# A change to a kernel

A Trainium2 kernel in Tile for eight cores. Each change is traced through the code before it is run; then its result is given, and at the end why.

## The inputs

From the reference program:

~~~python
kernel_name = 'mk_adj_resnorm_d4_adj_256_89f9fb'
~~~

The reference program's inputs, by name, type and shape, before any split over the cores:

~~~text
x: bfloat16 [16, 1024, 256]
adj: bfloat16 [16, 1024, 1024]
L0_gnn_W_q: bfloat16 [256, 256]
L0_gnn_W_k: bfloat16 [256, 256]
L0_gnn_W_v: bfloat16 [256, 256]
L0_gnn_W_e: bfloat16 [8, 1]
L0_gnn_W_o: bfloat16 [256, 256]
L1_gnn_gamma: bfloat16 [256]
L1_gnn_beta: bfloat16 [256]
L1_gnn_W_self: bfloat16 [256, 256]
L1_gnn_W_neigh: bfloat16 [256, 256]
L2_gnn_W_rel: bfloat16 [256, 256]
L2_gnn_b_rel: bfloat16 [256]
L2_gnn_W_root: bfloat16 [256, 256]
L2_gnn_ln_gamma: bfloat16 [256]
L2_gnn_ln_beta: bfloat16 [256]
L3_gnn_eps: bfloat16 [1]
L3_gnn_W1: bfloat16 [256, 512]
L3_gnn_b1: bfloat16 [512]
L3_gnn_W2: bfloat16 [512, 256]
L3_gnn_b2: bfloat16 [256]
~~~

## The kernel

This version passes the check below.

~~~python
from collections import deque
from contextlib import ExitStack
import concourse.bass as bass
from concourse import mybir
from concourse.masks import make_identity
BF = mybir.dt.bfloat16
F32 = mybir.dt.float32
I32 = mybir.dt.int32
ACT = mybir.ActivationFunctionType
ALU = mybir.AluOpType
PSUM = bass.MemoryType.PSUM
BIG = 1e30
EPS = 1e-5
NB, T, D, H, HD = 2, 8, 256, 8, 32
IB = 256
DVE_HEADS = ((3,), (1, 3))
def input_shard_spec():
    ax = ("core_a", "core_b", "hbm")
    return {"x": (ax, None, None), "adj": (ax, None, None)}
def kernel(tc, ins, outs):
    with ExitStack() as es:
        _body(tc, tc.nc, ins, outs, es)
def _body(tc, nc, ins, outs, es):
    nc.scalar.preload_act_table_set("natural_log_exp_and_others")
    const = es.enter_context(tc.tile_pool(name="const", bufs=1))
    sb = es.enter_context(tc.tile_pool(name="sb", bufs=2))
    small = es.enter_context(tc.tile_pool(name="small", bufs=4))
    ps_ = es.enter_context(tc.tile_pool(name="ps", bufs=1, space=PSUM))
    def bank(shape, dt, tag="mm"):
        return ps_.tile(shape, dt, name=tag, tag=tag, bufs={"sc": 5, "mm": 2, "acc": 1}[tag])
    xnat = [const.tile([128, T, D], BF, name=f"x0_{b}") for b in range(NB)]
    nat = {}
    def load_x(b):
        nc.sync.dma_start(out=xnat[b][:], in_=ins["x"][b].rearrange("(p t) f -> p t f", t=T))
    def load_adj(b, c):
        nat[b, c] = sb.tile([128, 2, 1024], BF, name="nat", tag="nat", bufs=3)
        nc.sync.dma_start(out=nat[b, c][:], in_=ins["adj"][b].rearrange("(p t) j -> p t j", t=T)[:, 2 * c : 2 * c + 2, :])
    def load_w(name, kt, cols, eng):
        w = const.tile([128, kt, cols], BF, name="w_" + name)
        eng.dma_start(out=w[:], in_=ins[name].rearrange("(k p) o -> p k o", p=128))
        return w
    load_x(0)
    wk, wq, wv = (load_w("L0_gnn_W_" + c, 2, D, nc.scalar) for c in "kqv")
    load_adj(0, 0)
    we_b = const.tile([128, H], BF, name="we_b")
    nc.gpsimd.dma_start(out=we_b[:], in_=ins["L0_gnn_W_e"].rearrange("h o -> (o h)").partition_broadcast(128))
    ident = const.tile([128, 128], BF, name="ident")
    make_identity(nc, ident[:])
    load_adj(0, 1)
    wo = load_w("L0_gnn_W_o", 2, D, nc.sync)
    load_adj(0, 2)
    load_adj(0, 3)
    ones = const.tile([128, 1], BF, name="ones")
    nc.vector.memset(ones[:], 1.0)
    eps_t = const.tile([128, 1], F32, name="eps_t")
    nc.vector.memset(eps_t[:], EPS)
    vx = [const.tile([128, T, H, HD + 1], BF, name=f"vx{b}") for b in range(NB)]
    for b in range(NB):
        nc.gpsimd.memset(vx[b][:, :, :, HD : HD + 1], 1.0)
    wef = const.tile([128, H], F32, name="wef")
    neg = const.tile([128, H], F32, name="neg")
    sgn = const.tile([128, H], F32, name="sgn")
    negi = const.tile([1, H], I32, name="negi")
    diag = const.tile([128, H, 128], BF, name="diag")
    nc.vector.tensor_copy(out=wef[:], in_=we_b[:])
    nc.vector.tensor_scalar(out=neg[:], in0=wef[:], scalar1=0.0, scalar2=None, op0=ALU.is_lt)
    nc.vector.tensor_copy(out=negi[:], in_=neg[0:1, :])
    nc.vector.tensor_scalar(out=sgn[:], in0=neg[:], scalar1=-2.0, scalar2=1.0, op0=ALU.mult, op1=ALU.add)
    nc.vector.tensor_tensor(out=wef[:], in0=wef[:], in1=sgn[:], op=ALU.mult)
    nc.vector.tensor_scalar(out=wef[:], in0=wef[:], scalar1=1e-20, scalar2=None, op0=ALU.max)
    nc.vector.tensor_tensor(out=wef[:], in0=wef[:], in1=sgn[:], op=ALU.mult)
    wT = {}
    def w_transpose(nm, w, eng):
        ps = bank([128, 2, D], BF, "sc")
        for kt in range(2):
            for ot in range(2):
                nc.tensor.transpose(ps[:, kt, ot * 128 : (ot + 1) * 128], w[:, ot, kt * 128 : (kt + 1) * 128], ident[:])
        wT[nm] = const.tile([128, 2, D], BF, name=f"wT{nm}")
        eng(out=wT[nm][:], in_=ps[:])
    adjT = [const.tile([128, T, 1024], BF, name=f"adjT{b}") for b in range(NB)]
    qT = [const.tile([128, 2, 1024], BF, name=f"qT{b}") for b in range(NB)]
    kT = [const.tile([128, 2, 1024], BF, name=f"kT{b}") for b in range(NB)]
    s_in = [const.tile([128, T], F32, name=f"s_in{b}") for b in range(NB)]
    s_out = [const.tile([128, T], F32, name=f"s_out{b}") for b in range(NB)]
    apn = {}
    xT = [None] * NB
    def cp(e, out, in_):
        (nc.scalar.copy if e == "A" else nc.vector.tensor_copy)(out=out, in_=in_)
    def x_transpose(b, tag, e):
        xT[b] = sb.tile([128, 2, 1024], BF, name="xT", tag="xT", bufs=1)
        for f in range(2):
            ps = bank([128, 1024], BF, tag)
            for t in range(T):
                nc.tensor.transpose(ps[:, t * 128 : (t + 1) * 128], xnat[b][:, t, f * 128 : (f + 1) * 128], ident[:])
            cp(e[f], xT[b][:, f, :], ps[:])
    def proj(b, nm, hg, ih, tag, e):
        dst = (qT if nm == "q" else kT)[b]
        ps = bank([128, 512], F32, tag)
        sl = slice(ih * 512, (ih + 1) * 512)
        for k in range(2):
            nc.tensor.matmul(ps[:], wT[nm][:, k, hg * 128 : (hg + 1) * 128], xT[b][:, k, sl], start=(k == 0), stop=(k == 1))
        if nm == "k":
            cp(e, dst[:, hg, sl], ps[:])
        elif e == "A":
            nc.scalar.mul(out=dst[:, hg, sl], in_=ps[:], mul=HD**-0.5)
        else:
            nc.vector.tensor_scalar(out=dst[:, hg, sl], in0=ps[:], scalar1=HD**-0.5, scalar2=None, op0=ALU.mult)
    def vproj(b, j2, tag, e):
        ps = bank([128, 2, D], F32, tag)
        for u in range(2):
            for k in range(2):
                jt = j2 * 2 + u
                nc.tensor.matmul(ps[:, u, :], xT[b][:, k, jt * 128 : (jt + 1) * 128], wT["v"][:, k, :], start=(k == 0), stop=(k == 1))
        for u in range(2):
            cp(e, vx[b][:, j2 * 2 + u, :, 0:HD], ps[:, u, :].rearrange("p (h d) -> p h d", d=HD))
    def adj_tile(b, c, u, tag, e, pool_an):
        if u == 0:
            apn[b, c] = sb.tile([128, 2, T, IB], BF, name="apn", tag="apn", bufs=2)
        ps = bank([128, T, 128], BF, tag)
        for tj in range(T):
            nc.tensor.transpose(ps[:, tj, :], nat[b, c][:, u, bass.DynSlice(tj, 128, T)], ident[:])
        t = 2 * c + u
        cs = slice(t * 128, (t + 1) * 128)
        us = slice(u * 128, (u + 1) * 128)
        cp(e, adjT[b][:, :, cs], ps[:])
        m = sb.tile([128, T, 128], BF, name="msk", tag="msk", bufs=2)
        nc.vector.tensor_scalar(out=m[:], in0=adjT[b][:, :, cs], scalar1=0.0, scalar2=-BIG, op0=ALU.is_equal, op1=ALU.mult)
        nc.vector.tensor_tensor(out=apn[b, c][:, 0, :, us], in0=adjT[b][:, :, cs], in1=m[:], op=ALU.add)
        (nc.gpsimd if pool_an else nc.vector).tensor_tensor(out=apn[b, c][:, 1, :, us], in0=adjT[b][:, :, cs], in1=m[:], op=ALU.subtract)
    def degrees(b, c):
        ps = bank([128, T + 2], F32, "mm")
        n = 0
        for tj in range(T):
            for u in range(2):
                nc.tensor.matmul(ps[:, tj : tj + 1], nat[b, c][:, u, bass.DynSlice(tj, 128, T)], ones[:], start=(n == 0), stop=False, skip_group_check=True)
                n += 1
        for u in range(2):
            for jt in range(T):
                nc.tensor.matmul(ps[:, T + u : T + u + 1], adjT[b][:, jt, (2 * c + u) * 128 : (2 * c + u + 1) * 128], ones[:], start=False, stop=(n == 31), skip_group_check=True)
                n += 1
        if c == 0:
            nc.vector.tensor_copy(out=s_out[b][:], in_=ps[:, 0:T])
        else:
            nc.vector.tensor_tensor(out=s_out[b][:], in0=ps[:, 0:T], in1=s_out[b][:], op=ALU.add)
        inv_sqrt(s_in[b][:, 2 * c : 2 * c + 2], ps[:, T : T + 2], 1.0, 2)
    def inv_sqrt(dst, src, sg, n):
        z = small.tile([128, n], F32, name="z", tag=f"z{n}")
        nc.vector.tensor_scalar(out=z[:], in0=src, scalar1=0.0, scalar2=None, op0=ALU.is_equal)
        nc.vector.tensor_tensor(out=dst, in0=src, in1=z[:], op=ALU.add)
        nc.scalar.activation(out=dst, in_=dst, func=ACT.Ln)
        nc.scalar.activation(out=dst, in_=dst, func=ACT.Exp, scale=-0.5)
        nc.vector.tensor_scalar(out=z[:], in0=z[:], scalar1=-sg, scalar2=sg, op0=ALU.mult, op1=ALU.add)
        nc.vector.tensor_tensor(out=dst, in0=dst, in1=z[:], op=ALU.mult)
    att = {}
    rs = [const.tile([128, 4, 2, 2, 4], F32, name=f"rs{b}") for b in range(NB)]
    def attention(b):
        pend = []
        def av(ib, hg, jp, ps, acc):
            for r in range(4):
                for u in range(2):
                    for it in range(2):
                        first = jp == 0 and u == 0 and r == 0 and it == 0
                        last = jp == 3 and u == 1 and r == 3 and it == 1
                        nc.tensor.matmul(acc[:, it, r, :], ps[r][:, u, it * 128 : (it + 1) * 128], vx[b][:, jp * 2 + u, hg * 4 + r, :],
                                         start=first, stop=last, skip_group_check=True)
            if jp == 3:
                w = rs[b][:, ib, hg, :, :]
                nc.vector.reciprocal(out=w, in_=acc[:, :, :, HD])
                nc.vector.tensor_tensor(out=att[b, ib][:, :, hg * 128 : (hg + 1) * 128].rearrange("p t (h d) -> p t h d", d=HD),
                                        in0=acc[:, :, :, 0:HD], in1=w.unsqueeze(3).to_broadcast([128, 2, 4, HD]), op=ALU.mult)
        for ib in range(4):
            isl = slice(ib * IB, (ib + 1) * IB)
            att[b, ib] = sb.tile([128, 2, D], BF, name="att", tag="att", bufs=3)
            for hg in range(2):
                acc = None
                for jp in range(4):
                    j0 = jp * 2
                    sc = [bank([128, 2, IB], F32, "sc") for _ in range(4)]
                    for u in range(2):
                        for r in range(4):
                            nc.tensor.matmul(sc[r][:, u, :], kT[b][32 * r : 32 * r + 32, hg, (j0 + u) * 128 : (j0 + u + 1) * 128],
                                             qT[b][32 * r : 32 * r + 32, hg, isl], start=(u == 0), stop=False, tile_position=(32 * r, 0), skip_group_check=True)
                    ps = []
                    for r in range(4):
                        h = hg * 4 + r
                        if r in DVE_HEADS[b]:
                            nc.vector.scalar_tensor_tensor(out=sc[r][:], in0=apn[b, ib][:, bass.ds(sel_dve[h], 1), j0 : j0 + 2, :].rearrange("p o j i -> p (o j) i"),
                                                           scalar=wef[:, h : h + 1], in1=sc[r][:], op0=ALU.mult, op1=ALU.add)
                        else:
                            nc.tensor.matmul(sc[r][:], diag[:, h, :], apn[b, ib][:, bass.ds(sel_pe[h], 1), j0 : j0 + 2, :].rearrange("p o j i -> p (o j) i"),
                                             start=False, stop=True, skip_group_check=True)
                    for r in range(4):
                        p = sb.tile([128, 2, IB], BF, name="P", tag="P", bufs=6)
                        nc.scalar.activation(out=p[:], in_=sc[r][:], func=ACT.Exp)
                        ps.append(p)
                    if pend:
                        av(*pend.pop())
                    if jp == 0:
                        acc = bank([128, 2, 4, HD + 1], F32, "acc")
                    pend.append((ib, hg, jp, ps, acc))
                    yield
            if ib == 3:
                av(*pend.pop())
                yield
    def ln(y, xo, xh=None, act=True):
        st = small.tile([128, 2, 6], F32, name="st", tag="st")
        mv = small.tile([128, 2, 2], F32, name="mv", tag="mv")
        rstd = small.tile([128, 2], F32, name="rstd", tag="rstd")
        nmr = small.tile([128, 2], F32, name="nmr", tag="nmr")
        for u in range(2):
            nc.vector.bn_stats(out=st[:, u, :], in_=y[:, u, :])
            nc.vector.bn_aggr(out=mv[:, u, :], in_=st[:, u, :])
        nc.scalar.activation(out=rstd[:], in_=mv[:, :, 1], func=ACT.Ln, bias=eps_t[:])
        nc.scalar.activation(out=rstd[:], in_=rstd[:], func=ACT.Exp, scale=-0.5)
        nc.vector.scalar_tensor_tensor(out=nmr[:], in0=mv[:, :, 0], scalar=-1.0, in1=rstd[:], op0=ALU.mult, op1=ALU.mult)
        for u in range(2):
            if act:
                nc.scalar.activation(out=xo[:, u, :], in_=y[:, u, :], func=ACT.Identity, scale=rstd[:, u : u + 1], bias=nmr[:, u : u + 1])
            else:
                nc.vector.tensor_scalar(out=xo[:, u, :], in0=y[:, u, :], scalar1=rstd[:, u : u + 1], scalar2=nmr[:, u : u + 1], op0=ALU.mult, op1=ALU.add)
        if xh is not None:
            r2 = small.tile([128, 2], F32, name="r2", tag="r2")
            nc.vector.tensor_tensor(out=r2[:], in0=rstd[:], in1=rstd[:], op=ALU.mult)
            nc.vector.tensor_tensor(out=r2[:], in0=r2[:], in1=mv[:, :, 1], op=ALU.mult)
            nc.scalar.activation(out=r2[:], in_=r2[:], func=ACT.Ln, bias=eps_t[:])
            nc.scalar.activation(out=r2[:], in_=r2[:], func=ACT.Exp, scale=-0.5)
            for u in range(2):
                nc.vector.tensor_scalar(out=xh[:, u, :], in0=xo[:, u, :], scalar1=r2[:, u : u + 1], scalar2=None, op0=ALU.mult)
    class Lazy(dict):
        def __init__(self, tag, shape, bufs):
            self.tag, self.shape, self.bufs = tag, shape, bufs
        def __missing__(self, b):
            self[b] = sb.tile(self.shape, BF, name=self.tag, tag=self.tag, bufs=self.bufs)
            return self[b]
    x1 = x2 = x3 = xo4 = Lazy("xs", [128, T, D], 2)
    hT = [Lazy("hT", [128, 2, 1024], 2)] * 2
    us = [Lazy("us", [128, T, D], 3) for _ in range(2)]
    W = {}
    def tsl(c):
        return slice(2 * c, 2 * c + 2)
    def to_T(b, l, c, src, g, be):
        ps = bank([128, 2, 256], BF)
        for f in range(2):
            for u in range(2):
                nc.tensor.transpose(ps[:, f, u * 128 : (u + 1) * 128], src[:, u, f * 128 : (f + 1) * 128], ident[:])
        for f in range(2):
            nc.vector.tensor_scalar(out=hT[l][b][:, f, c * 256 : (c + 1) * 256], in0=ps[:, f, :], scalar1=g[:, f : f + 1], scalar2=be[:, f : f + 1], op0=ALU.mult, op1=ALU.add)
    def post(b, c):
        ps = bank([128, 2, 256], BF)
        for f in range(2):
            for u in range(2):
                nc.tensor.transpose(ps[:, f, u * 128 : (u + 1) * 128], att[b, c][:, u, f * 128 : (f + 1) * 128], ident[:])
        aT = sb.tile([128, 2, 256], BF, name="aT", tag="aT")
        nc.vector.tensor_copy(out=aT[:], in_=ps[:])
        yield
        ps = bank([128, 2, D], F32)
        for u in range(2):
            for k in range(2):
                nc.tensor.matmul(ps[:, u, :], aT[:, k, u * 128 : (u + 1) * 128], wT["o"][:, k, :], start=(k == 0), stop=(k == 1))
        y = sb.tile([128, 2, D], F32, name="y", tag="y", bufs=2)
        nc.vector.tensor_tensor(out=y[:], in0=ps[:], in1=xnat[b][:, tsl(c), :], op=ALU.add)
        xh = sb.tile([128, 2, D], BF, name="xh", tag="xh", bufs=3)
        ln(y, x1[b][:, tsl(c), :], xh)
        yield
        to_T(b, 0, c, xh, W["g1"], W["be1"])
        yield
        ps = bank([128, 2, D], F32)
        for u in range(2):
            for k in range(2):
                t = 2 * c + u
                nc.tensor.matmul(ps[:, u, :], hT[0][b][:, k, t * 128 : (t + 1) * 128], W["wn"][:, k, :], start=(k == 0), stop=(k == 1))
        for u in range(2):
            t = 2 * c + u
            nc.vector.tensor_scalar(out=us[0][b][:, t, :], in0=ps[:, u, :], scalar1=s_in[b][:, t : t + 1], scalar2=None, op0=ALU.mult)
        yield
    def layer1(b):
        inv_sqrt(s_out[b][:], s_out[b][:], -1.0, T)
        for c in range(4):
            w = sb.tile([128, 2, D], F32, name="w", tag="w", bufs=2)
            ps = bank([128, 2, D], F32)
            for u in range(2):
                t = 2 * c + u
                for k in range(2):
                    nc.tensor.matmul(ps[:, u, :], hT[0][b][:, k, t * 128 : (t + 1) * 128], W["wsum"][:, k, :], start=(k == 0), stop=(k == 1))
            nc.scalar.copy(out=w[:], in_=ps[:])
            yield
            ps = bank([128, 2, D], F32)
            for u in range(2):
                t = 2 * c + u
                for jt in range(T):
                    nc.tensor.matmul(ps[:, u, :], adjT[b][:, jt, t * 128 : (t + 1) * 128], us[0][b][:, jt, :], start=(jt == 0), stop=(jt == T - 1))
                yield
            for u in range(2):
                t = 2 * c + u
                nc.vector.scalar_tensor_tensor(out=w[:, u, :], in0=ps[:, u, :], scalar=s_out[b][:, t : t + 1], in1=w[:, u, :], op0=ALU.mult, op1=ALU.add)
            a = sb.tile([128, 2, D], F32, name="a", tag="a", bufs=2)
            nc.scalar.activation(out=a[:], in_=w[:], func=ACT.Abs)
            nc.scalar.activation(out=a[:], in_=a[:], func=ACT.Exp, scale=-1.0)
            nc.scalar.activation(out=a[:], in_=a[:], func=ACT.Ln, bias=1.0)
            nc.vector.scalar_tensor_tensor(out=w[:], in0=w[:], scalar=0.0, in1=x1[b][:, tsl(c), :], op0=ALU.max, op1=ALU.add)
            y = sb.tile([128, 2, D], F32, name="y", tag="y", bufs=2)
            nc.vector.tensor_tensor(out=y[:], in0=w[:], in1=a[:], op=ALU.add)
            xh = sb.tile([128, 2, D], BF, name="xh", tag="xh", bufs=3)
            ln(y, x2[b][:, tsl(c), :], xh)
            yield
            to_T(b, 1, c, xh, W["g2"], W["be2"])
            yield
            ps = bank([128, 2, D], F32)
            for u in range(2):
                t = 2 * c + u
                for k in range(2):
                    nc.tensor.matmul(ps[:, u, :], hT[1][b][:, k, t * 128 : (t + 1) * 128], W["wrel"][:, k, :], start=(k == 0), stop=(k == 1))
            nc.scalar.copy(out=us[1][b][:, tsl(c), :], in_=ps[:])
            yield
    def layer2(b):
        for c in range(4):
            xx = sb.tile([128, 2, D], BF, name="xx", tag="xx", bufs=2)
            nc.gpsimd.tensor_tensor(out=xx[:], in0=x2[b][:, tsl(c), :], in1=x2[b][:, tsl(c), :], op=ALU.add)
            ps = bank([128, 2, D], F32)
            for u in range(2):
                t = 2 * c + u
                nc.tensor.matmul(ps[:, u, :], one_row[:], W["brel"][:], start=True, stop=False)
                for k in range(2):
                    nc.tensor.matmul(ps[:, u, :], hT[1][b][:, k, t * 128 : (t + 1) * 128], W["wroot"][:, k, :], start=False, stop=False)
                for jt in range(T):
                    nc.tensor.matmul(ps[:, u, :], adjT[b][:, jt, t * 128 : (t + 1) * 128], us[1][b][:, jt, :], start=False, stop=(jt == T - 1))
                yield
            y = sb.tile([128, 2, D], F32, name="y", tag="y", bufs=2)
            nc.vector.scalar_tensor_tensor(out=y[:], in0=ps[:], scalar=0.0, in1=xx[:], op0=ALU.max, op1=ALU.add)
            ln(y, x3[b][:, tsl(c), :])
            yield
    def layer3(b):
        h3 = sb.tile([128, 2, 1024], BF, name="h3", tag="xT", bufs=1)
        hid = {}
        def agg(ih, f):
            ps = bank([128, 512], F32)
            for jt in range(T):
                nc.tensor.matmul(ps[:], x3[b][:, jt, f * 128 : (f + 1) * 128], adjT[b][:, jt, ih * 512 : (ih + 1) * 512], start=(jt == 0), stop=False)
            for u in range(4):
                nc.tensor.matmul(ps[:, u * 128 : (u + 1) * 128], x3[b][:, ih * 4 + u, f * 128 : (f + 1) * 128], W["eident"][:], start=False, stop=(u == 3))
            cp("AD"[f], h3[:, f, ih * 512 : (ih + 1) * 512], ps[:])
        def hidden(ih, m):
            if m == 0:
                hid[ih] = sb.tile([128, 4, 512], BF, name="hid", tag="hid", bufs=1)
            isl = slice(ih * 512, (ih + 1) * 512)
            ps = bank([128, 512], F32)
            for k in range(2):
                nc.tensor.matmul(ps[:], W["w1"][:, k, m * 128 : (m + 1) * 128], h3[:, k, isl], start=(k == 0), stop=(k == 1))
            if m % 2 == 0:
                nc.scalar.activation(out=hid[ih][:, m, :], in_=ps[:], func=ACT.Relu, bias=W["b1"][:, m : m + 1])
            else:
                nc.vector.tensor_scalar(out=hid[ih][:, m, :], in0=ps[:], scalar1=W["b1"][:, m : m + 1], scalar2=0.0, op0=ALU.add, op1=ALU.max)
        def final(c):
            xb = sb.tile([128, 2, D], F32, name="xb", tag="xb", bufs=2)
            nc.gpsimd.tensor_tensor(out=xb[:], in0=x3[b][:, tsl(c), :], in1=W["b2"][:].unsqueeze(1).to_broadcast([128, 2, D]), op=ALU.add)
            ps = bank([128, 2, D], F32)
            for u in range(2):
                t = 2 * c + u
                for m in range(4):
                    nc.tensor.matmul(ps[:, u, :], hid[c // 2][:, m, (t % 4) * 128 : (t % 4 + 1) * 128], W["w2"][:, m, :], start=(m == 0), stop=(m == 3))
            y = sb.tile([128, 2, D], F32, name="y", tag="y", bufs=2)
            nc.vector.tensor_tensor(out=y[:], in0=ps[:], in1=xb[:], op=ALU.add)
            ln(y, xo4[b][:, tsl(c), :])
        for args in ((0, 0), (0, 1), (1, 0)):
            agg(*args)
            yield
        for m in range(4):
            hidden(0, m)
            yield
        agg(1, 1)
        yield
        for c in range(2):
            final(c)
            yield
        gather(b, 0)
        for m in range(4):
            hidden(1, m)
            yield
        for c in range(2, 4):
            final(c)
            yield
        gather(b, 1)
        yield
    dst = outs[0].rearrange("(r b) (p t) f -> b p r (t f)", b=NB, t=T)
    def gather(b, hf):
        ev = sb.tile([128, 8, 4 * D], BF, name="ev", tag="ev", bufs=1)
        with tc.collective(replica_groups=[list(range(8))], shared_outs=[ev[:]], sems=1) as cc:
            (recv,) = cc.sems
            n = cc.remote_dma_broadcast_einops(ev[:], xo4[b][:, hf * 4 : hf * 4 + 4, :].rearrange("p t f -> p (t f)"), remote_sem=recv, repeat="R p f -> S p R f")
            cc.wait_inc(recv, n, acquire=[ev[:]])
        for q in range(2):
            nc.sync.dma_start(out=dst[b][:, 4 * q : 4 * q + 4, hf * 4 * D : (hf + 1) * 4 * D], in_=ev[:, 4 * q : 4 * q + 4, :])
    x_transpose(0, "sc", "AD")
    w_transpose("k", wk, nc.scalar.copy)
    w_transpose("q", wq, nc.vector.tensor_copy)
    for hg in range(2):
        proj(0, "q", hg, 0, "sc", "D")
        for ih in range(2):
            proj(0, "k", hg, ih, "sc", "A")
    w_transpose("v", wv, nc.scalar.copy)
    for j2 in range(4):
        vproj(0, j2, "sc", "A")
    for u in range(2):
        adj_tile(0, 0, u, "sc", "A", False)
    for h in range(H):
        nc.vector.tensor_scalar(out=diag[:, h, :], in0=ident[:], scalar1=wef[:, h : h + 1], scalar2=None, op0=ALU.mult)
    sel_pe = [nc.tensor.value_load(negi[0:1, h : h + 1], min_val=0, max_val=1) for h in range(H)]
    dve_h = set(DVE_HEADS[0]) | set(DVE_HEADS[1])
    sel_dve = {h: nc.vector.value_load(negi[0:1, h : h + 1], min_val=0, max_val=1) for h in range(H) if h % 4 in dve_h}
    for hg in range(2):
        proj(0, "q", hg, 1, "sc", "D")
    w_transpose("o", wo, nc.vector.tensor_copy)
    one_row = const.tile([128, 128], BF, name="one_row")
    def load_rest():
        load_x(1)
        W["wn"], W["ws"] = load_w("L1_gnn_W_neigh", 2, D, nc.gpsimd), load_w("L1_gnn_W_self", 2, D, nc.gpsimd)
        def load_vec(name, kt):
            v = const.tile([128, kt], BF, name="v_" + name)
            nc.gpsimd.dma_start(out=v[:], in_=ins[name].rearrange("(k p) -> p k", p=128))
            vf = const.tile([128, kt], F32, name="vf_" + name)
            nc.gpsimd.tensor_copy(out=vf[:], in_=v[:])
            return vf
        W["g1"], W["be1"] = load_vec("L1_gnn_gamma", 2), load_vec("L1_gnn_beta", 2)
        W["wsum"] = const.tile([128, 2, D], BF, name="wsum")
        nc.gpsimd.tensor_tensor(out=W["wsum"][:], in0=W["ws"][:], in1=W["wn"][:], op=ALU.add)
        W["wrel"], W["wroot"] = load_w("L2_gnn_W_rel", 2, D, nc.gpsimd), load_w("L2_gnn_W_root", 2, D, nc.gpsimd)
        W["w1"], W["w2"] = load_w("L3_gnn_W1", 2, 512, nc.gpsimd), load_w("L3_gnn_W2", 4, D, nc.gpsimd)
        W["g2"], W["be2"] = load_vec("L2_gnn_ln_gamma", 2), load_vec("L2_gnn_ln_beta", 2)
        W["b1"] = load_vec("L3_gnn_b1", 4)
        W["b2"] = const.tile([128, D], BF, name="b2")
        nc.gpsimd.dma_start(out=W["b2"][:], in_=ins["L3_gnn_b2"][:].partition_broadcast(128))
        W["brel"] = const.tile([128, D], BF, name="brel")
        nc.gpsimd.memset(W["brel"][:], 0.0)
        nc.gpsimd.dma_start(out=W["brel"][0:1, :], in_=ins["L2_gnn_b_rel"][:].unsqueeze(0))
        nc.gpsimd.memset(one_row[:], 0.0)
        nc.gpsimd.memset(one_row[0:1, :], 1.0)
        epsb = const.tile([128, 1], BF, name="epsb")
        nc.gpsimd.dma_start(out=epsb[:], in_=ins["L3_gnn_eps"][:].partition_broadcast(128))
        eps1 = const.tile([128, 1], F32, name="eps1")
        nc.gpsimd.tensor_scalar(out=eps1[:], in0=epsb[:], scalar1=1.0, scalar2=None, op0=ALU.add)
        W["eident"] = const.tile([128, 128], BF, name="eident")
        nc.gpsimd.tensor_scalar(out=W["eident"][:], in0=ident[:], scalar1=eps1[:], scalar2=None, op0=ALU.mult)
    def call(fn, *a):
        fn(*a)
        yield
    def seq(*gens):
        for g in gens:
            yield from g
    def prep_chunk(b, c):
        for u in range(2):
            yield from call(adj_tile, b, c, u, "mm", "D", True)
        yield from call(degrees, b, c)
        if b == 0:
            load_adj(1, c)
    def prep_x1():
        yield from call(x_transpose, 1, "mm", "DD")
        for nm in "kq":
            for hg in range(2):
                for ih in range(2):
                    yield from call(proj, 1, nm, hg, ih, "mm", "D")
        for j2 in range(4):
            yield from call(vproj, 1, j2, "mm", "D")
    queue = deque()
    def background(n):
        while n > 0 and queue:
            try:
                next(queue[0])
                n -= 1
            except StopIteration:
                queue.popleft()
    def run(att_gen, steps, per):
        acc = 0.0
        for _ in range(steps):
            next(att_gen, None)
            acc += per
            background(int(acc))
            acc -= int(acc)
    load_rest()
    a0, a1 = attention(0), attention(1)
    queue.extend([call(degrees, 0, 0), call(load_adj, 1, 0), prep_chunk(0, 1)])
    run(a0, 8, 0.8)
    background(100)
    queue.extend([prep_chunk(0, 2), post(0, 0), prep_x1()])
    run(a0, 8, 1.25)
    queue.extendleft([post(0, 1), prep_chunk(0, 3)])
    queue.append(prep_chunk(1, 0))
    run(a0, 8, 2.0)
    queue.extendleft([post(0, 2)])
    run(a0, 9, 2.0)
    background(100)
    queue.extend([prep_chunk(1, 1), post(0, 3), layer1(0)])
    run(a1, 8, 2.2)
    queue.extendleft([post(1, 0), prep_chunk(1, 2)])
    queue.extend([layer2(0), layer3(0)])
    run(a1, 8, 2.2)
    queue.extendleft([post(1, 1), prep_chunk(1, 3)])
    run(a1, 8, 2.2)
    queue.extendleft([post(1, 2)])
    run(a1, 9, 2.2)
    for _ in seq(post(1, 3), layer1(1), layer2(1), layer3(1)):
        background(1)
    background(1000)
~~~

## The check

Each version is built for the chip and then run in the instruction-level simulator with its race detector on. The run must end, and the outputs must be finite and agree with the reference within bounds. A version can fail by a data race, a semaphore race, a deadlock, NaN or inf, wrong values, a read of memory that it has not written, or a refusal by the build. The simulator fills memory that was never written with NaN and refuses most reads of bytes that still belong to an earlier tile. Tile gives a tile its slot at its first write; tiles of one tag take their slots in the order in which the code first writes them, while other ready work may be reordered; a deadlock over slots is found when the kernel is built.

## Change 1, to the kernel above

~~~diff
--- before.py
+++ after.py
@@ -13,7 +13,7 @@
 EPS = 1e-5
 NB, T, D, H, HD = 2, 8, 256, 8, 32
 IB = 256
-DVE_HEADS = ((3,), (1, 3))
+DVE_HEADS = ((3,), (2, 3))
 def input_shard_spec():
     ax = ("core_a", "core_b", "hbm")
     return {"x": (ax, None, None), "adj": (ax, None, None)}
@@ -154,54 +154,58 @@
     att = {}
     rs = [const.tile([128, 4, 2, 2, 4], F32, name=f"rs{b}") for b in range(NB)]
     def attention(b):
-        pend = []
-        def av(ib, hg, jp, ps, acc):
-            for r in range(4):
+        pend = deque()
+        def av(n):
+            while len(pend) > n:
+                ib, hg, jp, r, p, acc = pend.popleft()
                 for u in range(2):
                     for it in range(2):
                         first = jp == 0 and u == 0 and r == 0 and it == 0
                         last = jp == 3 and u == 1 and r == 3 and it == 1
-                        nc.tensor.matmul(acc[:, it, r, :], ps[r][:, u, it * 128 : (it + 1) * 128], vx[b][:, jp * 2 + u, hg * 4 + r, :],
+                        if first:
+                            acc.append(bank([128, 2, 4, HD + 1], F32, "acc"))
+                        nc.tensor.matmul(acc[0][:, it, r, :], p[:, u, it * 128 : (it + 1) * 128], vx[b][:, jp * 2 + u, hg * 4 + r, :],
                                          start=first, stop=last, skip_group_check=True)
-            if jp == 3:
-                w = rs[b][:, ib, hg, :, :]
-                nc.vector.reciprocal(out=w, in_=acc[:, :, :, HD])
-                nc.vector.tensor_tensor(out=att[b, ib][:, :, hg * 128 : (hg + 1) * 128].rearrange("p t (h d) -> p t h d", d=HD),
-                                        in0=acc[:, :, :, 0:HD], in1=w.unsqueeze(3).to_broadcast([128, 2, 4, HD]), op=ALU.mult)
+                if jp == 3 and r == 3:
+                    w = rs[b][:, ib, hg, :, :]
+                    nc.vector.reciprocal(out=w, in_=acc[0][:, :, :, HD])
+                    nc.vector.tensor_tensor(out=att[b, ib][:, :, hg * 128 : (hg + 1) * 128].rearrange("p t (h d) -> p t h d", d=HD),
+                                            in0=acc[0][:, :, :, 0:HD], in1=w.unsqueeze(3).to_broadcast([128, 2, 4, HD]), op=ALU.mult)
         for ib in range(4):
             isl = slice(ib * IB, (ib + 1) * IB)
             att[b, ib] = sb.tile([128, 2, D], BF, name="att", tag="att", bufs=3)
             for hg in range(2):
-                acc = None
+                acc = []
                 for jp in range(4):
                     j0 = jp * 2
-                    sc = [bank([128, 2, IB], F32, "sc") for _ in range(4)]
+                    lag = len(pend)
+                    sc = [None] * 4
+                    def bias(r, sel):
+                        return apn[b, ib][:, bass.ds(sel[hg * 4 + r], 1), j0 : j0 + 2, :].rearrange("p o j i -> p (o j) i")
+                    for r in range(4):
+                        sc[r] = bank([128, 2, IB], F32, "sc")
+                        if r not in DVE_HEADS[b]:
+                            nc.tensor.matmul(sc[r][:], diag[:, hg * 4 + r, :], bias(r, sel_pe), start=True, stop=False, skip_group_check=True)
+                        if r < 3:
+                            lag -= 1
+                            av(max(lag, 2))
                     for u in range(2):
                         for r in range(4):
                             nc.tensor.matmul(sc[r][:, u, :], kT[b][32 * r : 32 * r + 32, hg, (j0 + u) * 128 : (j0 + u + 1) * 128],
-                                             qT[b][32 * r : 32 * r + 32, hg, isl], start=(u == 0), stop=False, tile_position=(32 * r, 0), skip_group_check=True)
-                    ps = []
+                                             qT[b][32 * r : 32 * r + 32, hg, isl], start=(u == 0 and r in DVE_HEADS[b]), stop=(u == 1),
+                                             tile_position=(32 * r, 0), skip_group_check=True)
+                    av(2)
                     for r in range(4):
                         h = hg * 4 + r
                         if r in DVE_HEADS[b]:
-                            nc.vector.scalar_tensor_tensor(out=sc[r][:], in0=apn[b, ib][:, bass.ds(sel_dve[h], 1), j0 : j0 + 2, :].rearrange("p o j i -> p (o j) i"),
-                                                           scalar=wef[:, h : h + 1], in1=sc[r][:], op0=ALU.mult, op1=ALU.add)
-                        else:
-                            nc.tensor.matmul(sc[r][:], diag[:, h, :], apn[b, ib][:, bass.ds(sel_pe[h], 1), j0 : j0 + 2, :].rearrange("p o j i -> p (o j) i"),
-                                             start=False, stop=True, skip_group_check=True)
+                            nc.vector.scalar_tensor_tensor(out=sc[r][:], in0=bias(r, sel_dve), scalar=wef[:, h : h + 1], in1=sc[r][:], op0=ALU.mult, op1=ALU.add)
                     for r in range(4):
-                        p = sb.tile([128, 2, IB], BF, name="P", tag="P", bufs=6)
+                        p = sb.tile([128, 2, IB], BF, name="P", tag="P", bufs=8)
                         nc.scalar.activation(out=p[:], in_=sc[r][:], func=ACT.Exp)
-                        ps.append(p)
-                    if pend:
-                        av(*pend.pop())
-                    if jp == 0:
-                        acc = bank([128, 2, 4, HD + 1], F32, "acc")
-                    pend.append((ib, hg, jp, ps, acc))
+                        pend.append((ib, hg, jp, r, p, acc))
                     yield
-            if ib == 3:
-                av(*pend.pop())
-                yield
+        av(0)
+        yield
     def ln(y, xo, xh=None, act=True):
         st = small.tile([128, 2, 6], F32, name="st", tag="st")
         mv = small.tile([128, 2, 2], F32, name="mv", tag="mv")
~~~

### Trace

**Step 1. The diff, hunk by hunk.**
- `DVE_HEADS` for batch 1 goes from `(1, 3)` to `(2, 3)`. This touches `sel_dve`, `wef`, and which `sc` banks get a diagonal matmul.
- `pend` becomes a deque with one entry per head, and `av(n)` drains it to n entries. The `acc` bank is requested at the first value matmul, through a list.
- The bias matmul moves ahead of the score matmuls with `start=True`. Score matmuls of PE heads accumulate onto it.
- `av` calls are placed between bias matmuls and after the scores; `P` goes from 6 to 8 buffers.
- The drain `av(0); yield` runs once, after all `ib`.

**Step 2. Head selection.** `dve_h` is now {2, 3}, so `sel_dve` has keys 2, 3, 6, 7. `bias(r, sel_dve)` uses `hg * 4 + r` for r in `DVE_HEADS[b]`, giving 3, 7 for batch 0 and 2, 3, 6, 7 for batch 1. All exist. Four vector registers are loaded, as before. `sel_pe` covers all eight. `bias` is called at once, so its captured `j0`, `hg`, `ib` are current.

**Step 3. Score accumulation.** For a PE head the diagonal matmul with `start=True` writes 2·256 fp32 = 2048 bytes, a full bank on 128 partitions. The score matmuls then have start False for both u. The Trainium skill's PSUM page says a matmul without `first_mm` adds where the bit is set, so each half adds once. For a DVE head, u=0 carries start and clears the bank's bits, and u=1 finds its columns clear and overwrites. The sums hold.

Could row tiles collide in a bank? Tiles r=0..3 write four separate `sc` tiles, one bank each. The diagonal matmul spans all the rows, including the row tile that later writes its bank, so this is not a pair of disjoint row tiles.

**Step 4. `sc` slots.** First writes for batch 0 come in the order 0, 1, 2 (diagonal), then 3 (score). For batch 1 they are 0, 1 (diagonal), then 2, 3 (score, u=0). With five slots, tile 4n+r needs the Exp of tile 4n+r−5, which is written earlier in the code. No cycle appears.

**Step 5. `P` slots and the deque by hand.** Number the rounds n = ib·8 + hg·4 + jp.
- Round 0: `pend` is empty, nothing is drained, and it ends at 4.
- Round 1: `lag` is 4; `av(3)`, `av(2)`, `av(2)`, then `av(2)`. Two are popped, and it ends at 6.
- Round 2 onward: `lag` is 6; `av(5)`, `av(4)`, `av(3)`, then `av(2)`. The pops are (n−2, r=2), (n−2, r=3), (n−1, r=0), (n−1, r=1). It ends at 6.

Before the Exps two remain, plus four new makes 6 of 8 buffers. Tile 4n+3 needs 4n−5 released, whose value matmuls are already written. No deadlock here.

**Step 6. `acc`.** `first` is true only at jp=0, r=0, u=0, it=0, where `acc.append(bank(...))` runs. Size is 2·4·33·4 = 1056 bytes, under 2048. FIFO order puts jp=3, r=3 and its reciprocal and multiply before the next group's first pop. One start clears the bank; later columns overwrite on first touch. The values are correct.

**Step 7. When is `att[b, ib]` complete?** Columns 128..255 come from hg=1, whose last entry is round 8·ib+7, r=3. By step 5 that entry is popped in round 8·ib+9 (at r=1). In the old code the whole of round 8·ib+7 was consumed in round 8·ib+8. The completing write is therefore one generator step later. Does every `post` still follow it?

**Step 8. `post(0, 0)`.** It stands behind `prep_chunk(0, 2)` in the queue, and `run(a0, 8, 1.25)` gives 1, 1, 1, 2 background steps. The chunk takes three, so `post` begins in the fourth step, after round 11. Round 9 is already written, so this one holds.

**Step 9. `post(0, 1)`.** `extendleft([post(0, 1), prep_chunk(0, 3)])` reverses the list, so the chunk is first. Step one (round 16) runs its two adjacency tiles. Step two (round 17) runs degrees, then the first stage of `post`. Round 17's attention code is emitted before `background`, and it holds the completing write. This is in time, with no step to spare.

**Step 10. `post(0, 2)`.** `queue.extendleft([post(0, 2)])` puts it alone at the front. `run(a0, 9, 2.0)` does `next(att_gen, None)`, which is round 24, then `background(2)`. Round 24 pops (22, 2), (22, 3), (23, 0), (23, 1). Left in `pend` are (23, 2) and (23, 3). The condition `if jp == 3 and r == 3` has not been met for ib=2, hg=1, so columns 128..255 of `att[0, 2]` have no writer yet.

The background then runs the first stage of `post(0, 2)`: `nc.tensor.transpose(ps[:, f, ...], att[b, c][:, u, f * 128 : (f + 1) * 128], ident[:])`. At f=1 this reads exactly those columns. The write comes only in round 25.

**Step 11. Can scheduling repair that order?** Dependencies are recorded in traced order. The read comes first, so the later multiply is a write after a read and is held behind it. No earlier write of those bytes under this tile exists: only hg=0 wrote, columns 0..127. The tile has a slot from that write, so the read has an address. If the slot is fresh, the bytes are NaN fill; if it is the one `att[0, 0]` released, they are an earlier tile's data. Either is a read of bytes this tile never wrote.

**Step 12. Remaining places.** `post(1, 0)` and `post(1, 1)` stand behind a three-step chunk with 2.2 per step, so they start after rounds 9 and 17. `post(1, 2)` stands alone at the front and repeats the fault. `post(0, 3)` and `post(1, 3)` follow the ninth step, where `av(0)` drains. The generator still yields 33 times, matching 8+8+8+9.

**Step 13. Weighing.** Slots, banks and accumulation hold. The fault is the one-step-later completion against `post(0, 2)`, fixed by traced order and present on every schedule. NaN in the outputs would be a consequence if the slot is fresh; the first event is the read of the unwritten half. The forecast is failure by reading memory not yet written.

Verdict before the run: it reads memory that it has not written, or goes out of bounds (chance of passing: 4 in 100).

### Result

The version produced NaN or inf.

~~~text
concourse.bass_interp.WorkerFailure: Worker process crashed during simulation: 1 (exit code 1), 2 (exit code 1), 3 (exit code 1), 4 (exit code 1), 5 (exit code 1), 6 (exit code 1), 7 (exit code 1), 8 (exit code 1)
Worker 1 raised bass_rust.NonfiniteError: mm_1898 has 32768 nan elements, 50%
(The other workers' errors are in this exception's `raised`, and on stderr.)
~~~

## Trying a fix

Step 10 found this fault, and step 12 its repeat at `post(1, 2)`. The message fits: `mm_1898` has 32768 NaN of the 65536 elements in `post`'s `[128, 2, 256]` transpose bank, the f=1 half. Each `post` needs one more attention step before it is queued.

~~~diff
--- before.py
+++ after.py
@@ -490,6 +490,7 @@
     queue.append(prep_chunk(1, 0))
     run(a0, 8, 2.0)
+    run(a0, 1, 2.0)
     queue.extendleft([post(0, 2)])
-    run(a0, 9, 2.0)
+    run(a0, 8, 2.0)
     background(100)
     queue.extend([prep_chunk(1, 1), post(0, 3), layer1(0)])
@@ -500,6 +501,7 @@
     queue.extendleft([post(1, 1), prep_chunk(1, 3)])
     run(a1, 8, 2.2)
+    run(a1, 1, 2.2)
     queue.extendleft([post(1, 2)])
-    run(a1, 9, 2.2)
+    run(a1, 8, 2.2)
     for _ in seq(post(1, 3), layer1(1), layer2(1), layer3(1)):
         background(1)
~~~

Each `post(b, 2)` now starts after round 25, whose drain writes the missing `att` half. The steps still total 33 per batch, and background totals stay 18 and 19. Round 24 of batch 0 now starts `prep_chunk(1, 0)`; its `apn` slot was last read in round 23, so no slot cycle is expected. A suspended layer holds at most one of two `mm` banks. A hidden second fault is the remaining risk. Chance of passing: 88 in 100.

The patched version passed the check.

The pass bears out the cause; the patched version was not run on a chip. It cures the fault: both `post(b, 2)` reads are now traced after round 25 writes the missing half. The price is that each `post(b, 2)` starts one attention step later; that round's background goes to other queued work. The hunk for batch 1 was not tested alone. `post(0, 1)`, `post(1, 0)` and `post(1, 1)` still rely on the three-step chunk before them, with no step to spare.

## Why change 1 failed

Tile takes its dependencies from the traced order, so a read traced before the only write of its bytes is never held for it. Before the change, the whole of round 23 was consumed in round 24, ahead of that round's background.

On a chip (not run) this does harm: the code traces the read before the write, so heads 4 to 7 of that chunk are taken from whatever bytes the slot holds.

The trace in hindsight. The forecast of failure and the fault it named were right. Step 10 decided it. Step 13 missed only the kind: it forecast a report of memory read before it was written, while the run stopped on NaN in an intermediate tile. Step 11 left open whether the slot was fresh or the one `att[0, 0]` released; the NaN result points to fresh bytes. The repeat at `post(1, 2)` in step 12 was not reached by the failing run, and the patched version no longer has it. The bank and slot conclusions of steps 3 to 6 hold in the patched version, which keeps that code.

To carry over. When a change makes a generator finish a tile in a later step than before, recount for each consumer queued by step number which step traces the last write to that tile, above all where a consumer is put at the queue's front with no filler before it.
